# A change to a kernel

A Trainium2 kernel in raw Bass. Each change is traced through the code before it is run; then its result is given, and at the end why.

## The inputs

From the reference program:

~~~python
kernel_name = 'mk_decoder_postln_d1_seqx_r4_7a6ce6'
~~~

The reference program's inputs, by name, type and shape:

~~~text
x: float32 [4, 512, 256]
ctx_1024: float32 [4, 512, 256]
L0_attn_Wq: float32 [256, 256]
L0_attn_bq: float32 [256]
L0_attn_Wk: float32 [256, 256]
L0_attn_bk: float32 [256]
L0_attn_Wv: float32 [256, 256]
L0_attn_bv: float32 [256]
L0_attn_Wo: float32 [256, 256]
L0_attn_bo: float32 [256]
L0_xattn_Wq: float32 [256, 256]
L0_xattn_bq: float32 [256]
L0_xattn_Wk: float32 [256, 256]
L0_xattn_bk: float32 [256]
L0_xattn_Wv: float32 [256, 256]
L0_xattn_bv: float32 [256]
L0_xattn_Wo: float32 [256, 256]
L0_xattn_bo: float32 [256]
L0_ffn_gate_w: float32 [256, 8]
L0_ffn_gate_b: float32 [8]
L0_ffn_w1: float32 [8, 256, 1024]
L0_ffn_b1: float32 [8, 1024]
L0_ffn_w2: float32 [8, 1024, 256]
L0_ffn_b2: float32 [8, 256]
L0_ffn_ws1: float32 [256, 1024]
L0_ffn_bs1: float32 [1024]
L0_ffn_ws2: float32 [1024, 256]
L0_ffn_bs2: float32 [256]
~~~

## The kernel

This version passes the check below. Parts that the changes do not touch are left out, as marked.

~~~python
from contextlib import ExitStack
import concourse.bass as bass
from concourse import mybir
F = mybir.dt.float32
FR = mybir.dt.float32r
I32 = mybir.dt.int32
ACT = mybir.ActivationFunctionType
ALU = mybir.AluOpType
AX = mybir.AxisListType.X
P = 128
B, S, D = 4, 512, 256
T = B * S
NT = S // P
KD = D // P
E, HID = 8, 1024
# ... lines 16 to 19 left out
UNITS = 16
SCALE1 = 1.0 / 16.0
# ... lines 22 to 40 left out
def build(nc, x_d, xT_d, cT_d, w_d, brow_d, bcol_d, gate_w_d, gate_b_d,
          w1_d, b1T_d, w2_d, b2_d, ws1_d, bs1T_d, ws2_d, bs2_d, out_d):
    ctx = ExitStack()
    with ctx:
        def sb(name, shape, dt=F, stack=ctx):
            return stack.enter_context(nc.sbuf_tensor(name, shape, dt))
# ... lines 47 to 50 left out
        X = sb("X", [P, B * NT, D])
        ident = sb("ident", [P, P])
        zero = sb("zero", [P, 1, 1])
        causal = sb("causal", [P, P])
        brow = sb("brow", [P, 3, D])
        bcol = sb("bcol", [P, 5, KD])
        logits = sb("logits", [P, B * NT, E])
        half_pow = sb("half_pow", [P, NT])
        stats = sb("stats", [P, NT, 6])
        mv = sb("mv", [P, NT, 2])
# ... lines 61 to 67 stand in the diff
        W_s = [sb("w1_s", [P, 4, 2, KD, D], FR, att)]
        q_stack = sb("q_stack", [P, HEADS, S], FR, att)
        W_s.append(sb("w2_s", [P, 4, 2, KD, D], FR, att))
        k_stack = sb("k_stack", [P, HEADS // 2, S], FR, att)
        a_s = sb("a_s", [P, 2, KD, S], FR, att)
        c_s = sb("c_s", [P, 2, KD, S], FR, att)
# ... lines 74 to 106 stand in the diff
        att.close()
        EW = 2 * KD * HID
# ... lines 109 to 155 left out
        mean_f = sb("mean_f", [P, B, NT, 2], F, fin)
        var_f, rstd_f, bias_f = (sb(n, [P, B, NT], F, fin) for n in ("var_f", "rstd_f", "bias_f"))
# ... lines 158 to 166 stand in the diff
          g_ps g_out lg_ps lg_out lgT_ps lgT_out
          ws_in we_in eb_in r_step r_exp r_exp_in r_ps table_ready slots_ready
# ... lines 169 to 178 left out
        def mm3(pe, out, lhs, rhs, first=True, last=True, check=False):
# ... lines 180 to 184 left out
        def _(sp):
            for i in range(4):
                sp.dma_start(raw1[:, i, :, :], w_d[i].rearrange("(k p) n -> p k n", p=P)).then_inc(s["w1_in"], 16)
            sp.dma_start(x_raw[:, :, :], xT_d[:, 0:S].rearrange("(k p) t -> p k t", p=P)).then_inc(s["x_raw_in"], 16)
# ... lines 189 to 195 stand in the diff
                sp.dma_start(X[:, NT * b:NT * b + NT, :],
                             x_d[b * S:(b + 1) * S, :].rearrange("(n p) d -> p n d", p=P)).then_inc(s["x_in"], 16)
            sp.dma_start(c_raw[:, :, :], cT_d[:, 0:S].rearrange("(k p) t -> p k t", p=P)).then_inc(s["c_raw_in"], 16)
            sp.wait_ge(s["pad_set"], 4)
            sp.dma_start(slot_rows[:, 0:D].rearrange("(i p) d -> p i d", p=P),
                         attn[:, 0:1, :].broadcast_to([P, TILES, D])).then_inc(s["pad_out"], 16)
            sp.dma_start(slot_rows[:, D:].rearrange("(i p) d -> p i d", p=P), pad_end[:, :, :]).then_inc(s["pad_out"], 16)
# ... lines 203 to 295 left out
        def _(pool):
# ... lines 297 to 304 left out
            nc.gpsimd.memset(zero[:, :, :], 0.0).then_inc(s["zeroed"], 1)
            pool.wait_ge(s["zeroed"], 1)
            split(a_s, x_raw, (("x_raw_in", 16),), "xa_hi", "xa_lo", 0)
            nc.gpsimd.memset(ident[:, :], 0.0).then_inc(s["consts"], 1)
            nc.gpsimd.memset(causal[:, :], 0.0).then_inc(s["consts"], 1)
            nc.gpsimd.memset(half_pow[:, :], -0.5).then_inc(s["consts"], 1)
            pool.wait_ge(s["consts"], 3)
            nc.gpsimd.affine_select(out=ident[:, :], in_=ident[:, :], compare_op=ALU.not_equal, fill=1.0,
# ... lines 313 to 318 stand in the diff
            pool.wait_ge(s["pad_set"], 3)
            nc.gpsimd.tensor_copy(pad_end[:, :, 0], pad_no[:, :]).then_inc(s["pad_set"], 1)
            pool.wait_ge(s["w2_in"], 16 * 4)
            for i in range(4):
                nc.gpsimd.tensor_copy(W_s[1][:, i, 0, :, :], raw2[:, i, :, :]).then_inc(s["wsplit_hi"], 1)
            for i in range(4):
                pool.wait_ge(s["wsplit_hi"], i + 1)
                nc.gpsimd.tensor_tensor(W_s[1][:, i, 1, :, :], raw2[:, i, :, :],
                                        W_s[1][:, i, 0, :, :].bitcast(F), ALU.subtract).then_inc(s["wsplit"], 1)
            pool.wait_ge(s["b_in"], 64)
            pool.wait_ge(s["x_in"], 16 * B)
            pool.wait_ge(s["bvo"], 1)
            for b in range(B):
                Xb = X[:, NT * b:NT * b + NT, :]
                nc.gpsimd.tensor_tensor(Xb, Xb, brow[:, 0:1, :].broadcast_to([P, NT, D]), ALU.add)\
                    .then_inc(s["xbo"], 1)
            nc.gpsimd.memset(q_stack[:, :, :].bitcast(F), 0.0).then_inc(s["masks"], 1)
            nc.gpsimd.memset(mx[:, :, :, :], -NEG).then_inc(s["masks"], 1)
            pool.wait_ge(s["wsplit"], 4)
            nc.gpsimd.memset(v_aug[:, :, :, :], 0.0).then_inc(s["masks"], 1)
# ... lines 339 to 354 stand in the diff
                if not first:
# ... lines 356 to 396 left out
            nc.gpsimd.tensor_copy(tile_no[:, :], table[:, :]).then_inc(s["consts2"], 1)
# ... lines 398 to 428 left out
            for b in range(B):
                Xb = X[:, NT * b:NT * b + NT, :]
# ... lines 431 to 453 left out
        def _(act):
            def copy(out, in_, name):
                nc.scalar.activation(out, in_, ACT.Copy).then_inc(s[name], 1)
            def copy_bias(out, in_, bias, name):
                nc.scalar.activation(out, in_, ACT.Identity, bias=bias).then_inc(s[name], 1)
            def glue_and_attention1(g, n):
# ... lines 460 to 462 left out
                if n is not None:
                    for j in range(4):
                        act.wait_ge(s["qk1_ps"], 4 * n + j + 1)
                        copy_bias((q1_s, c_s)[j // 2][:, 0, j % 2, :], ps[:, 4 + j, :],
                                  bcol[:, j // 2, j % 2:j % 2 + 1], "qk1_hi")
                    for j in range(2):
                        act.wait_ge(s["v1_ps"], 2 * n + j + 1)
                        copy(v_s[:, 0, 2 * j:2 * j + 2, :], ps[:, j, :].rearrange("p (n d) -> p n d", n=2), "v1_hi")
                if g is not None:
                    act.wait_ge(s["at_ps"], g + 1)
                    copy(a_s[:, 0, :, :], ps[:, 2:4, :], "at_hi")
# ... lines 474 to 484 stand in the diff
                    expo(1)
                    turned(0)
                    expo(2)
                    turned(1)
# ... lines 489 to 498 stand in the diff
                    for p in range(PAIRS):
                        act.wait_ge(stacked[p], 16 * PAIR_DMAS * 2 * b)
# ... lines 501 to 506 stand in the diff
                            act.wait_ge(s["v2_ps"], 2 * b + i + 1)
                            copy(v_wait[:, 2 * i:2 * i + 2, :], ps[:, 4 + i, :].rearrange("p (n d) -> p n d", n=2), "v2_out")
            def half(a, c, free):
                if c is not None:
                    for u in range(UNITS):
                        m, i = u // 2, (u // 2) % NT
                        w = 2 * P * len(side_blocks(i))
                        bank = 2 if a is None and u % 2 else 4
                        at = 2 * UNITS * c + 2 * u
                        act.wait_ge(s["b_ps"], at + 1)
                        if m >= 2:
                            act.wait_ge(s["pv_done"], 8 * c + m - 1)
                        nc.scalar.activation(pT[:, m % 2, u % 2, 0:2 * P], ps[:, bank, 256:512], ACT.Exp, scale=SCALE2)\
                            .then_inc(s["b_exp"], 1)
                        act.wait_ge(s["b_ps"], at + 2)
                        nc.scalar.activation(pT[:, m % 2, u % 2, 2 * P:2 * P + w], ps[:, bank + 1, 0:w], ACT.Exp,
                                             scale=SCALE2).then_inc(s["b_exp"], 1)
                        if u == 9:
                            out_local(c, 0)
                    out_local(c, 1)
                if a is not None:
                    if free:
                        act.wait_ge(s["aug_in"], 64 * a)
                    act.wait_ge(s["augT_ps"], a + 1)
                    copy(augT[:, :], ps[0:4 * HALF, 2, :], "augT_out")
# ... lines 532 to 534 left out
            def local_weight(c, h):
                nc.scalar.activation(wloc[:, :, :], dloc[:, h, :, :], ACT.Exp, scale=-SCALE2).then_inc(s["w_exp"], 1)
            def body(b, first, last):
                half(2 * b, None if first else 2 * b - 1, not first)
                glue_and_attention1(None if first else b - 1, None if last else b + 1)
                half(2 * b + 1, 2 * b, True)
                if not first:
# ... lines 542 to 557 stand in the diff
                act.wait_ge(s["sxT_ps"], c + 1)
                if not first:
                    act.wait_ge(s["sx_lo"], c)
                copy(xT_full[:, :, :], ps[:, 7, :].rearrange("p (k t) -> p k t", k=KD), "sxT_out")
            def shared_gelu(c, first=False):
                for j in range(NH // 2):
# ... lines 564 to 566 left out
                    for i in range(2):
                        last = nc.scalar.activation(h_full[:, 2 * j + i, :], ps[:, j, i * CT:(i + 1) * CT], ACT.Gelu,
                                                    bias=b1T[:, 2 * j + i:2 * j + i + 1])
                    last.then_inc(s["sh_out"], 1)
            act.wait_ge(s["lgT_out"], B)
            act.wait_ge(s["x_kept"], 2 * B)
# ... lines 573 to 629 left out
            for b in range(B):
                act.wait_ge(s["f_bias"], b + 1)
                for n in range(NT):
                    last = nc.scalar.activation(fo[:, b, n, :], fo[:, b, n, :], ACT.Identity,
                                                scale=rstd_f[:, b, n:n + 1], bias=bias_f[:, b, n:n + 1])
                last.then_inc(s["f_out"], 1)
        @block.vector
        def _(dve):
            def lo_of(out, full, hi, name):
                nc.vector.tensor_tensor(out, full, hi.bitcast(F), ALU.subtract).then_inc(s[name], 1)
            def lo_of_bias(out, full, bias, hi, name):
                nc.vector.scalar_tensor_tensor(out=out, in0=full, scalar=bias, in1=hi.bitcast(F),
                                               op0=ALU.add, op1=ALU.subtract).then_inc(s[name], 1)
# ... lines 643 to 685 stand in the diff
                    combine(2 * g + 1, 1)
                if n is not None:
                    for j in range(4):
                        dve.wait_ge(s["qk1_hi"], 4 * n + j + 1)
# ... lines 690 to 692 left out
                    for j in range(2):
                        dve.wait_ge(s["v1_hi"], 2 * n + j + 1)
                        lo_of(v_s[:, 1, 2 * j:2 * j + 2, :], ps[:, j, :].rearrange("p (n d) -> p n d", n=2),
                              v_s[:, 0, 2 * j:2 * j + 2, :], "v1_lo")
                if g is not None:
                    dve.wait_ge(s["at_hi"], g + 1)
# ... lines 699 to 775 stand in the diff
                        k0, nb = max(n - 1, 0), 3 if 0 < n < NT - 1 else 2
                        r0 = k0 - n + 1
                        dve.wait_ge(s["a_ps"], UNITS * a + u + 1)
# ... lines 779 to 788 stand in the diff
                    dve.wait_ge(s["a_red"], UNITS * a + UNITS)
                    nc.vector.tensor_reduce(ncross[:, :, :], mx[:, :, :, :], AX, ALU.min).then_inc(s["aug_step"], 1)
                    dve.wait_ge(s["aug_step"], at + 1)
                    nc.vector.tensor_tensor(dloc[:, h, :, :], mx[:, :, :, 1], ncross[:, :, :], ALU.subtract)
                    nc.vector.tensor_copy(aug[:, :, 0, :], ncross[:, :, :]).then_inc(s["aug_step"], 1)
                    dve.wait_ge(s["aug_step"], at + 2)
                    nc.vector.tensor_tensor(aug[:, :, 1, :], ncross[:, :, :], aug[:, :, 0, :].bitcast(F), ALU.subtract)
                    nc.vector.tensor_copy(aug[:, :, 2, :], dloc[:, h, :, :]).then_inc(s["aug_step"], 1)
                    dve.wait_ge(s["aug_step"], at + 3)
                    nc.vector.tensor_tensor(aug[:, :, 3, :], dloc[:, h, :, :], aug[:, :, 2, :].bitcast(F), ALU.subtract)\
                        .then_inc(s["aug_ready"], 1)
                elif c is not None:
                    out_cross(c, 0)
                if c is not None:
                    out_cross(c, 1)
            def combine(c, h):
# ... lines 805 to 809 left out
                at = 6 * c
                k = [0]
                def link(ins):
                    k[0] += 1
                    ins.then_inc(s["cb_step"], 1)
                    dve.wait_ge(s["cb_step"], at + k[0])
# ... lines 816 to 826 left out
                link(nc.vector.tensor_tensor(av, part(0, 0, DH),
                                             cw[:, 1, :, :].unsqueeze(3).broadcast_to([P, NT, HALF, DH]), ALU.mult))
                nc.vector.tensor_tensor(av, av, cmb[:, :, :, :], ALU.add).then_inc(s["cb_out"], 1)
# ... lines 830 to 844 stand in the diff
            with dve.Fori(1, B - 1) as b:
                body(b, False, False)
# ... lines 847 to 853 stand in the diff
                ins.then_inc(s["r_step"], 1)
# ... lines 855 to 992 left out
            def bias(b):
                dve.wait_ge(s["f_pow"], b + 1)
                nc.vector.scalar_tensor_tensor(out=bias_f[:, b, :], in0=mean_f[:, b, :, 0], scalar=-1.0,
                                               in1=rstd_f[:, b, :], op0=ALU.mult, op1=ALU.mult).then_inc(s["f_bias"], 1)
# ... lines 997 to 1002 left out
        def _(pe):
            def keep_clock(n, w=None, bank=5):
                w = W_s[1][:, 0, 0, :, :].rearrange("p k n -> p (k n)") if w is None else w
                for _ in range(n):
                    nc.tensor.matmul(ps[:, bank, :], w[:, 0:P], w, start=True, stop=True)
# ... lines 1008 to 1015 stand in the diff
                        m = mm3(pe, ps[:, bank + n // 2, (n % 2) * D:(n % 2 + 1) * D],
                                lambda l: src[:, l, k, n * P:(n + 1) * P], lambda l: w[:, i, l, k, :],
# ... lines 1018 to 1020 left out
            def glue_and_attention1(g, n, cg, cn):
# ... lines 1022 to 1026 left out
                if n is not None:
                    if isinstance(n, int) and n == 0:
                        pe.wait_ge(s["w1_in"], 64)
# ... lines 1030 to 1033 left out
                        m.then_inc(s["wvo_ps"], 1)
                        pe.wait_ge(s["b_in"], 64)
                        for k in range(KD):
# ... lines 1037 to 1043 stand in the diff
                            m = mm3(pe, ps[:, 4 + j, :], lambda l: w[:, j // 2, l, k, (j % 2) * P:(j % 2 + 1) * P],
                                    lambda l: a_s[:, l, k, :], k == 0, k == KD - 1)
                        m.then_inc(s["qk1_ps"], 1)
                if g is not None:
# ... lines 1048 to 1079 stand in the diff
                        m.then_inc(s["pt_ps"], 1)
                    for i in range(NT):
# ... lines 1082 to 1108 stand in the diff
                    pe.wait_ge(s["wsplit"], 4)
                else:
# ... lines 1111 to 1126 stand in the diff
                    for k in range(KD):
# ... lines 1128 to 1138 stand in the diff
            def half(a, c, ha, hc, full):
                def pv_local(m):
# ... lines 1141 to 1166 left out
                for u in range(UNITS):
# ... lines 1168 to 1180 left out
                    if c is not None:
                        g, i, p = u // 8, (u // 2) % NT, hc * (HALF // 2) + 2 * (u // 8) + u % 2
                        bank = 2 if a is None and u % 2 else 4
# ... lines 1184 to 1210 left out
            def turn_out(c):
                pe.wait_ge(s["oc_out"], 2 * c + 2)
                pe.wait_ge(s["os_out"], 2 * c + 2)
                for n in range(NT):
                    for k in range(2):
                        for g in range(2):
                            m = nc.tensor.transpose(ps[:, n, (2 * k + g) * P:(2 * k + g + 1) * P],
                                                    oT[:, g, k, n * P:(n + 1) * P], ident[:, :])
                m.then_inc(s["cb_ps"], 1)
            def body(b, first, last):
                half(2 * b, None if first else 2 * b - 1, 0, 1, not first)
                pe.wait_ge(s["augT_out"], 2 * b + 1)
                glue_and_attention1(None if first else b - 1, None if last else b + 1, 2 * b, 2 * b + 1)
                pe.wait_ge(s["v_set"], b + 1)
                half(2 * b + 1, 2 * b, 1, 0, not first)
                if not last:
# ... lines 1227 to 1237 stand in the diff
            body(0, True, False)
            with pe.Fori(1, B - 1) as b:
                body(b, False, False)
# ... lines 1241 to 1247 stand in the diff
                    pe.wait_ge(s["sxT_out"], c)
# ... lines 1249 to 1253 left out
            def shared_hidden(c, first=False):
                pe.wait_ge(s["sx_lo"], c + 1)
                for j in range(NH // 2):
                    if not first:
                        pe.wait_ge(s["sh_out"], 4 * c + j - 3)
                    for i in range(2):
                        for k in range(KD):
                            at = k * HID + (2 * j + i) * P
# ... lines 1262 to 1264 left out
            def shared_output(c, first=False):
                if not first:
                    pe.wait_ge(s["sy_out"], c)
                for h in range(NH):
                    if h % (NH // 2) == 0:
                        pe.wait_ge(s["sh_lo"], 2 * c + h // (NH // 2) + 1)
                    at = KD * HID + h * D
# ... lines 1272 to 1383 left out
def kernel(**inputs):
# ... lines 1385 to 1388 left out
    lay = {"x": a["x"].reshape(T, D), "xT": a["x"].reshape(T, D).T, "cT": a["ctx_1024"].reshape(T, D).T}
    for n in _WEIGHTS:
        lay[n] = a[n].T if "xattn" in n or n == "L0_attn_Wv" else a[n]
# ... lines 1392 to 1398 stand in the diff
    lay["bs1T"] = a["L0_ffn_bs1"].reshape(NH, P).T
    arrays = {f"in_{n}": np.ascontiguousarray(v) for n, v in lay.items()}
# ... lines 1401 to 1407 left out
~~~

## The check

Each version is built for the chip and then run in the instruction-level simulator with its race detector on. The run must end, and the outputs must be finite and agree with the reference within bounds. A version can fail by a data race, a semaphore race, a deadlock, NaN or inf, wrong values, a read of memory that it has not written, or a refusal by the build. The simulator fills memory that was never written with NaN and refuses most reads of bytes that still belong to an earlier tile.

## Change 1, to the kernel above

~~~diff
--- before.py
+++ after.py
@@ -61,7 +61,7 @@
         rstd = sb("rstd", [P, NT])
         var_eps = sb("var_eps", [P, NT])
         gate_w = sb("gate_w", [P, KD, E])
-        gate_b = sb("gate_b", [E, 1])
+        gate_b = sb("gate_b", [P, 1])
         pad_no = sb("pad_no", [P, TILES], I32)
         pad_end = sb("pad_end", [P, TILES, 2])
         att = ExitStack()
@@ -74,33 +74,35 @@
         q_s = sb("q_s", [P, KD, 2, S], FR, att)
         k_s = sb("k_s", [P, KD, 2, S], FR, att)
         v_s = sb("v_s", [P, 2, NT, D], FR, att)
-        pT_s = sb("pT_s", [P, 2, NT, S], FR, att)
+        pT_s = sb("pT_s", [P, 2, NT * (NT + 1) // 2, P], FR, att)
+        mask_s = sb("mask_s", [P, 2, P], FR, att)
         aug = sb("aug", [P, NT, 4, HALF], FR, att)
         augT = sb("augT", [4 * HALF, S], FR, att)
         x_raw = sb("x_raw", [P, KD, S], F, att)
         c_raw = sb("c_raw", [P, KD, S], F, att)
         v_wait = c_raw[:, :, :].rearrange("p k t -> p (k t)").rearrange("p (n d) -> p n d", n=NT)
-        res = sb("res", [P, NT, D], F, att)
+        res = sb("res", [P, 2, NT, D], F, att)
         v_aug = sb("v_aug", [P, NT, HEADS, 32], F, att)
         pT = sb("pT", [P, 2, 2, 768], F, att)
         probs = pT[:, :, :, :].rearrange("p a b c -> p (a b c)")[:, 0:NT * S].rearrange(
             "p (n k) -> p n k", n=NT)
+        pT_flat = pT[:, :, :, :].rearrange("p a b c -> p (a b c)")
+        x2T = pT_flat[:, 0:KD * S].rearrange("p (k t) -> p k t", k=KD)
+        lgT = pT_flat[:, KD * S:KD * S + P]
         raw2 = v_aug[:, :, :, :].rearrange("p a b c -> p (a b c)").rearrange(
             "p (w k n) -> p w k n", w=4, k=KD)
         attn = sb("attn", [P, NT, D], F, att)
-        lgT = attn[:, :, :].rearrange("p n d -> p (n d)")[0:E, 0:S]
         mx = sb("mx", [P, NT, HALF, 3], F, att)
         ncross = sb("ncross", [P, NT, HALF], F, att)
         dloc = sb("dloc", [P, 2, NT, HALF], F, att)
         wloc = sb("wloc", [P, NT, HALF], F, att)
         cw = sb("cw", [P, 4, NT, HALF], F, att)
         cmb = sb("cmb", [P, NT, HALF, DH], F, att)
-        nmax = sb("nmax", [P, 2, NT], F, att)
+        nmax = sb("nmax", [P, NT], F, att)
         den = sb("den", [P, 2, NT], F, att)
         turned = ExitStack()
         oT = sb("oT", [P, 2, 2, S], F, turned)
         oT_flat = oT[:, :, :, :].rearrange("p a b c -> p (a b c)")
-        x2T = oT_flat[:, 0:KD * S].rearrange("p (k t) -> p k t", k=KD)
         raw1 = oT_flat[:, 0:4 * KD * D].rearrange("p (w k n) -> p w k n", w=4, k=KD)
         turned.close()
         q1_s = sb("q1_s", [P, 2, KD, S], FR, att)
@@ -158,9 +160,9 @@
         fo = sb("fo", [P, B, NT, D], F, fin)
         fin.close()
         ps = ctx.enter_context(nc.psum_tensor("ps", [P, 8, 512], F))
-        names = """x_in w1_in w2_in w1_hi w1_lo wvo_ps bvo_ps bvo b_in x_raw_in c_raw_in wsplit wsplit_hi consts consts2 masks xbo pad_set pad_out
-          xa_hi xa_lo qk1_ps qk1_hi qk1_lo v1_ps v1_hi v1_lo s1_ps s1_step s1_max s1_exp p1_step p1_norm
-          pt_ps pt_hi pt_lo w1_ps ln_step ln_pow ln_out x_kept zeroed k_ones
+        names = """x_in w1_in w2_in w1_hi w1_lo wvo_ps bvo_ps bvo bq_set b_in x_raw_in c_raw_in wsplit wsplit_hi consts consts2 masks xbo pad_set pad_out
+          xa_hi xa_lo qk1_ps qk1_hi qk1_lo v1_ps v1_hi v1_lo s1_ps s1_max s1_exp p1_den
+          pt_ps pt_hi pt_lo w1_ps ln_res ln_step ln_pow ln_out x_kept zeroed k_ones
           x1_ps x1_hi x1_lo ctx_hi ctx_lo qk2_ps qk2_hi qk2_lo aug_in v_set
           a_ps a_red aug_step aug_ready augT_ps augT_out b_ps b_exp pv_done oc_out os_out
           cb_ps w_exp cb_step cb_out v2_ps v2_out at_ps at_hi at_lo w2_ps
@@ -189,7 +191,7 @@
             sp.dma_start(bcol[:, :, :].rearrange("p i k -> p (i k)"), bcol_d).then_inc(s["b_in"], 16)
             sp.dma_start(brow[:, :, :], brow_d.partition_broadcast(P)).then_inc(s["b_in"], 16)
             sp.dma_start(gate_w[:, :, :], gate_w_d.rearrange("(k p) e -> p k e", p=P)).then_inc(s["b_in"], 16)
-            sp.dma_start(gate_b[:, :], gate_b_d.rearrange("(e o) -> e o", o=1)).then_inc(s["b_in"], 16)
+            sp.dma_start(gate_b[:, :], gate_b_d.rearrange("(p o) -> p o", o=1)).then_inc(s["b_in"], 16)
             for i in range(4):
                 sp.dma_start(raw2[:, i, :, :], w_d[4 + i].rearrange("(k p) n -> p k n", p=P)).then_inc(s["w2_in"], 16)
             for b in range(B):
@@ -313,6 +315,9 @@
                                     base=0, pattern=[[-1, P]], channel_multiplier=1).then_inc(s["consts"], 1)
             nc.gpsimd.affine_select(out=causal[:, :], in_=causal[:, :], compare_op=ALU.is_ge, fill=NEG,
                                     base=0, pattern=[[-1, P]], channel_multiplier=1).then_inc(s["consts"], 1)
+            pool.wait_ge(s["consts"], 5)
+            nc.gpsimd.tensor_copy(mask_s[:, 0, :], ident[:, :]).then_inc(s["consts"], 1)
+            nc.gpsimd.tensor_copy(mask_s[:, 1, :], causal[:, :]).then_inc(s["consts"], 1)
             nc.gpsimd.memset(attn[:, 0, :], 0.0).then_inc(s["pad_set"], 1)
             nc.gpsimd.memset(pad_end[:, :, :], 0.0).then_inc(s["pad_set"], 1)
             nc.gpsimd.iota(pad_no[:, :], pattern=[[P, TILES]], base=2 * T, channel_multiplier=1).then_inc(s["pad_set"], 1)
@@ -339,16 +344,16 @@
             pool.wait_ge(s["masks"], 3)
             nc.gpsimd.memset(v_aug[:, :, :, DH:DH + 1], 1.0).then_inc(s["masks"], 1)
             def norm_pow(c):
-                pool.wait_ge(s["ln_step"], 4 * c + 4)
+                pool.wait_ge(s["ln_step"], 3 * c + 3)
                 nc.gpsimd.tensor_tensor(rstd[:, :], var_eps[:, :], half_pow[:, :], ALU.pow).then_inc(s["ln_pow"], 1)
             def keep(b, c, bias):
                 pool.wait_ge(s["ln_out"], c + 1)
                 Xb = X[:, bass.ts(b, NT), :]
                 if bias:
-                    nc.gpsimd.tensor_tensor(Xb, res[:, :, :], brow[:, 2:3, :].broadcast_to([P, NT, D]), ALU.add)\
+                    nc.gpsimd.tensor_tensor(Xb, res[:, 0, :, :], brow[:, 2:3, :].broadcast_to([P, NT, D]), ALU.add)\
                         .then_inc(s["x_kept"], 1)
                 else:
-                    nc.gpsimd.tensor_copy(Xb, res[:, :, :]).then_inc(s["x_kept"], 1)
+                    nc.gpsimd.tensor_copy(Xb, res[:, 1, :, :]).then_inc(s["x_kept"], 1)
             def body(b, first, last):
                 if not last:
                     split(a_s, x_raw, (("x_raw_in", 16 * b + 32), ("qk2_ps", 4 * b + 4)), "xa_hi", "xa_lo", b + 1)
@@ -474,11 +479,12 @@
                 def expo(i):
                     act.wait_ge(s["s1_max"], NT * n + i + 1)
                     w = (i + 1) * P
-                    nc.scalar.activation(probs[:, i, 0:w], ps[:, 4 + i, 0:w], ACT.Exp, bias=nmax[:, 1, i:i + 1],
-                                         scale=SCALE1, accum_out=den[:, 0, i:i + 1]).then_inc(s["s1_exp"], 1)
+                    nc.scalar.activation(probs[:, i, 0:w], ps[:, 4 + i, 0:w], ACT.Exp, bias=nmax[:, i:i + 1],
+                                         accum_out=den[:, 0, i:i + 1]).then_inc(s["s1_exp"], 1)
                 def turned(i):
                     act.wait_ge(s["pt_ps"], NT * n + i + 1)
-                    copy(pT_s[:, 0, 0:i + 1, i * P:(i + 1) * P],
+                    at = i * (i + 1) // 2
+                    copy(pT_s[:, 0, at:at + i + 1, :],
                          ps[:, PT_BANK[i], 0:(i + 1) * P].rearrange("p (j q) -> p j q", q=P), "pt_hi")
                 if n is not None:
                     expo(0)
@@ -489,10 +495,10 @@
                     expo(3)
                     turned(2)
                     turned(3)
-                if g is not None:
-                    act.wait_ge(s["g_ps"], g + 1)
-                    copy(x2T, ps[:, 2:4, :], "g_out")
-            def project2(b, first):
+            def gate_rows(g, bank):
+                act.wait_ge(s["g_ps"], g + 1)
+                copy(x2T, ps[:, bank:bank + 2, :], "g_out")
+            def project2(b, first, g):
                 act.wait_ge(s["x1_ps"], b + 1)
                 copy(a_s[:, 0, :, :], ps[:, 4:6, :], "x1_hi")
                 if not first:
@@ -501,6 +507,8 @@
                 for j, (dst, blk) in enumerate(((k_s, 0), (q_s, 0), (k_s, 1), (q_s, 1))):
                     act.wait_ge(s["qk2_ps"], 4 * b + j + 1)
                     copy_bias(dst[:, blk, 0, :], ps[:, 7 - j % 2, :], bcol[:, 4 - j % 2, blk:blk + 1], "qk2_hi")
+                    if j == 0 and g is not None:
+                        gate_rows(g, 0)
                     if j == 1:
                         act.wait_ge(s["ctx_lo"], b + 1)
                         for i in range(2):
@@ -542,16 +550,20 @@
                     act.wait_ge(s["cb_out"], 2 * b)
                 local_weight(2 * b, 0)
                 if not last:
-                    project2(b + 1, False)
+                    project2(b + 1, False, None if first else b - 1)
+                else:
+                    gate_rows(b - 1, 0)
             act.wait_ge(s["b_in"], 64)
+            act.wait_ge(s["bq_set"], 1)
             glue_and_attention1(None, 0)
-            project2(0, True)
+            project2(0, True, None)
             body(0, True, False)
             with act.Fori(1, B - 1) as b:
                 body(b, False, False)
             body(B - 1, False, True)
             half(None, 2 * B - 1, True)
             glue_and_attention1(B - 1, None)
+            gate_rows(B - 1, 2)
             def x_rows(c):
                 nc.scalar.activation(xs[:, :, :], X[:, bass.ds(2 * c, 2), :], ACT.Copy).then_inc(s["sx_out"], 1)
             def x_turned(c, first=False):
@@ -643,43 +655,58 @@
             dve.wait_ge(s["w1_in"], 64)
             qk = raw1[:, 0:2, :, :].rearrange("p w k n -> p w (k n)")
             qk_hi = W_s[0][:, 0:2, 0, :, :].rearrange("p w k n -> p w (k n)")
-            nc.vector.tensor_copy(qk_hi, qk).then_inc(s["w1_hi"], 1)
-            dve.wait_ge(s["w1_hi"], 1)
-            lo_of(W_s[0][:, 0:2, 1, :, :].rearrange("p w k n -> p w (k n)"), qk, qk_hi, "w1_lo")
+            for i, scale in enumerate((SCALE1, 1.0)):
+                nc.vector.tensor_scalar(qk_hi[:, i, :], qk[:, i, :], scale, None, ALU.mult).then_inc(s["w1_hi"], 1)
+            for i, scale in enumerate((SCALE1, 1.0)):
+                dve.wait_ge(s["w1_hi"], i + 1)
+                nc.vector.scalar_tensor_tensor(out=W_s[0][:, i, 1, :, :].rearrange("p k n -> p (k n)"), in0=qk[:, i, :],
+                                               scalar=scale, in1=qk_hi[:, i, :].bitcast(F),
+                                               op0=ALU.mult, op1=ALU.subtract).then_inc(s["w1_lo"], 1)
+            dve.wait_ge(s["b_in"], 64)
+            nc.vector.tensor_scalar(bcol[:, 0, :], bcol[:, 0, :], SCALE1, None, ALU.mult).then_inc(s["bq_set"], 1)
             dve.wait_ge(s["wvo_ps"], 1)
             vo_hi = W_s[0][:, 2, 0, :, :].rearrange("p k n -> p (k n)")
             nc.vector.tensor_copy(vo_hi, ps[:, 0, :]).then_inc(s["w1_hi"], 1)
-            dve.wait_ge(s["w1_hi"], 2)
+            dve.wait_ge(s["w1_hi"], 3)
             lo_of(W_s[0][:, 2, 1, :, :].rearrange("p k n -> p (k n)"), ps[:, 0, :], vo_hi, "w1_lo")
             dve.wait_ge(s["bvo_ps"], 1)
             nc.vector.tensor_tensor(brow[:, 0, :], ps[:, 1, 0:D], brow[:, 0, :], ALU.add).then_inc(s["bvo"], 1)
             nc.vector.memset(k_stack[96:P, :, :].bitcast(F), 1.0).then_inc(s["k_ones"], 1)
-            def norm_stats(c):
-                at = 4 * c
+            def norm_stats(c, slot):
+                at = 3 * c
+                dve.wait_ge(s["ln_res"], c + 1)
+                for n in range(NT):
+                    last = nc.vector.bn_stats(stats[:, n, :], res[:, slot, n, :])
+                last.then_inc(s["ln_step"], 1)
                 dve.wait_ge(s["ln_step"], at + 1)
-                for n in range(NT):
-                    last = nc.vector.bn_stats(stats[:, n, :], res[:, n, :])
-                last.then_inc(s["ln_step"], 1)
-                dve.wait_ge(s["ln_step"], at + 2)
                 nc.vector.memset(var_eps[:, :], 0.0)
                 for n in range(NT):
                     last = nc.vector.bn_aggr(mv[:, n, :], stats[:, n, :])
                 last.then_inc(s["ln_step"], 1)
-                dve.wait_ge(s["ln_step"], at + 3)
+                dve.wait_ge(s["ln_step"], at + 2)
                 nc.vector.tensor_scalar(var_eps[:, :], mv[:, :, 1], EPS, None, ALU.add).then_inc(s["ln_step"], 1)
-            def norm_apply(c):
+            def norm_apply(c, slot):
                 dve.wait_ge(s["ln_pow"], c + 1)
                 for n in range(NT):
-                    last = nc.vector.tensor_scalar(res[:, n, :], res[:, n, :], mv[:, n, 0:1], rstd[:, n:n + 1],
+                    last = nc.vector.tensor_scalar(res[:, slot, n, :], res[:, slot, n, :], mv[:, n, 0:1], rstd[:, n:n + 1],
                                                    ALU.subtract, ALU.mult)
                 last.then_inc(s["ln_out"], 1)
-            def residual(b, banks, name):
+            def residual2(b):
                 for j in range(2):
-                    dve.wait_ge(s[name], 2 * b + j + 1)
-                    last = nc.vector.tensor_tensor(res[:, 2 * j:2 * j + 2, :],
-                                                   ps[:, banks + j, :].rearrange("p (n d) -> p n d", n=2),
+                    dve.wait_ge(s["w2_ps"], 2 * b + j + 1)
+                    last = nc.vector.tensor_tensor(res[:, 1, 2 * j:2 * j + 2, :],
+                                                   ps[:, 2 + j, :].rearrange("p (n d) -> p n d", n=2),
                                                    X[:, bass.ds(NT * b + 2 * j, 2), :], ALU.add)
-                last.then_inc(s["ln_step"], 1)
+                last.then_inc(s["ln_res"], 1)
+            def residual1(b):
+                dve.wait_ge(s["p1_den"], b + 1)
+                for i in range(NT):
+                    if i % 2 == 0:
+                        dve.wait_ge(s["w1_ps"], 2 * b + i // 2 + 1)
+                    last = nc.vector.scalar_tensor_tensor(
+                        out=res[:, 0, i, :], in0=ps[:, i // 2, (i % 2) * D:(i % 2 + 1) * D], scalar=den[:, 1, i:i + 1],
+                        in1=X[:, bass.ds(NT * b + i, 1), :].rearrange("p o d -> p (o d)"), op0=ALU.mult, op1=ALU.add)
+                last.then_inc(s["ln_res"], 1)
             def glue_and_attention1(g, n, cg, cn):
                 first = isinstance(n, int) and n == 0
                 if g is not None:
@@ -699,77 +726,61 @@
                     lo_of(a_s[:, 1, :, :], ps[:, 2:4, :], a_s[:, 0, :, :], "at_lo")
                 def maximum(i):
                     dve.wait_ge(s["s1_ps"], NT * n + i + 1)
-                    diag = ps[:, 4 + i, i * P:(i + 1) * P]
-                    nc.vector.tensor_tensor(diag, diag, causal[:, :], ALU.add).then_inc(s["s1_step"], 1)
-                    dve.wait_ge(s["s1_step"], 2 * (NT * n + i) + 1)
-                    nc.vector.tensor_reduce(nmax[:, 0, i:i + 1], ps[:, 4 + i, 0:(i + 1) * P], AX, ALU.max, negate=True)\
-                        .then_inc(s["s1_step"], 1)
-                    dve.wait_ge(s["s1_step"], 2 * (NT * n + i) + 2)
-                    nc.vector.tensor_scalar(nmax[:, 1, i:i + 1], nmax[:, 0, i:i + 1], SCALE1, None, ALU.mult)\
+                    nc.vector.tensor_reduce(nmax[:, i:i + 1], ps[:, 4 + i, 0:(i + 1) * P], AX, ALU.max, negate=True)\
                         .then_inc(s["s1_max"], 1)
-                def normalise(i):
-                    dve.wait_ge(s["s1_exp"], NT * n + i + 1)
-                    nc.vector.reciprocal(den[:, 1, i:i + 1], den[:, 0, i:i + 1]).then_inc(s["p1_step"], 1)
-                    dve.wait_ge(s["p1_step"], NT * n + i + 1)
-                    w = (i + 1) * P
-                    nc.vector.tensor_scalar(probs[:, i, 0:w], probs[:, i, 0:w], den[:, 1, i:i + 1], None, ALU.mult)\
-                        .then_inc(s["p1_norm"], 1)
                 def turned(i):
                     dve.wait_ge(s["pt_hi"], NT * n + i + 1)
-                    lo_of(pT_s[:, 1, 0:i + 1, i * P:(i + 1) * P],
+                    at = i * (i + 1) // 2
+                    lo_of(pT_s[:, 1, at:at + i + 1, :],
                           ps[:, PT_BANK[i], 0:(i + 1) * P].rearrange("p (j q) -> p j q", q=P),
-                          pT_s[:, 0, 0:i + 1, i * P:(i + 1) * P], "pt_lo")
+                          pT_s[:, 0, at:at + i + 1, :], "pt_lo")
                 if n is not None:
-                    if first:
-                        dve.wait_ge(s["consts"], 5)
                     maximum(0)
                     maximum(1)
-                    normalise(0)
                     maximum(2)
-                    normalise(1)
                     turned(0)
                     maximum(3)
-                    normalise(2)
                     turned(1)
-                    normalise(3)
+                if g is not None:
+                    dve.wait_ge(s["x_kept"], cg if cn is None else cg - 1)
+                    residual2(g)
+                if n is not None:
                     turned(2)
                     turned(3)
-                if g is not None:
-                    dve.wait_ge(s["x_kept"], cg)
-                    residual(g, 2, "w2_ps")
-                    norm_stats(cg)
-                    norm_apply(cg)
-                if n is not None:
+                    dve.wait_ge(s["s1_exp"], NT * n + NT)
+                    nc.vector.reciprocal(den[:, 1, :], den[:, 0, :]).then_inc(s["p1_den"], 1)
                     if first:
                         dve.wait_ge(s["xbo"], B)
+                    elif g is None:
+                        dve.wait_ge(s["x_kept"], cn)
                     else:
-                        dve.wait_ge(s["x_kept"], cn)
-                    if g is not None:
-                        dve.wait_ge(s["g_ps"], g + 1)
-                    residual(n, 0, "w1_ps")
-                if g is not None:
-                    dve.wait_ge(s["lg_ps"], g + 1)
-                    nc.vector.tensor_scalar(lgT, ps[0:E, 4, :], gate_b[:, 0:1], None, ALU.add).then_inc(s["lg_out"], 1)
-            def gates(b):
+                        dve.wait_ge(s["x_kept"], cn - 1)
+                    residual1(n)
+            def gate_logits(g, bank):
+                dve.wait_ge(s["lg_ps"], g + 1)
+                nc.vector.tensor_scalar(lgT, ps[:, bank, 0:P], gate_b[:, 0:1], None, ALU.add).then_inc(s["lg_out"], 1)
+            def gates(b, bank):
                 dve.wait_ge(s["lgT_ps"], b + 1)
                 nc.vector.tensor_copy(logits[:, bass.ts(b, NT), :],
-                                      ps[:, 6, 0:NT * E].rearrange("p (n e) -> p n e", e=E)).then_inc(s["lgT_out"], 1)
+                                      ps[:, bank, P:2 * P].rearrange("p (n e) -> p n e", e=32)[:, :, 0:E]).then_inc(s["lgT_out"], 1)
             def project2(b, g, c):
                 dve.wait_ge(s["x1_hi"], b + 1)
                 lo_of(a_s[:, 1, :, :], ps[:, 4:6, :], a_s[:, 0, :, :], "x1_lo")
-                if g is not None:
-                    gates(g)
                 for j, (t, blk) in enumerate(((k_s, 0), (q_s, 0), (k_s, 1), (q_s, 1))):
                     dve.wait_ge(s["qk2_hi"], 4 * b + j + 1)
                     lo_of_bias(t[:, blk, 1, :], ps[:, 7 - j % 2, :], bcol[:, 4 - j % 2, blk:blk + 1], t[:, blk, 0, :], "qk2_lo")
+                    if j == 0 and g is not None:
+                        gate_logits(g, 3)
                     if j == 1 and c is not None:
                         if g is None:
                             dve.wait_ge(s["pad_out"], 32)
+                        else:
+                            gates(g, 3)
                         combine(c, 0)
             def out_cross(c, g):
                 dve.wait_ge(s["pv_done"], 8 * c + 4 * g + 4)
                 nc.vector.tensor_copy(oT[:, g, 1, :], ps[:, 7, :]).then_inc(s["os_out"], 1)
-            def half(a, c, h, norm=None):
+            def half(a, c, h, norms=()):
                 if a is not None:
                     for u in range(UNITS):
                         p, n = u // NT, u % NT
@@ -779,10 +790,11 @@
                         nc.vector.tensor_reduce(mx[:, n, 2 * p:2 * p + 2, r0:r0 + nb],
                                                 ps[:, 2 * (u % 2):2 * (u % 2) + 2, 0:nb * P].rearrange("p h (b k) -> p h b k", k=P),
                                                 AX, ALU.max, negate=True).then_inc(s["a_red"], 1)
-                        if u == 1 and norm is not None:
-                            norm_stats(norm)
-                        if u == 3 and norm is not None:
-                            norm_apply(norm)
+                        for k, (ln, slot) in enumerate(norms):
+                            if u == 1 + 3 * k:
+                                norm_stats(ln, slot)
+                            if u == 3 + 3 * k:
+                                norm_apply(ln, slot)
                         if u == 9 and c is not None:
                             out_cross(c, 0)
                     at = 3 * a
@@ -830,15 +842,16 @@
             def body(b, first, last):
                 half(2 * b, None if first else 2 * b - 1, 0)
                 glue_and_attention1(None if first else b - 1, None if last else b + 1, 2 * b, 2 * b + 1)
-                half(2 * b + 1, 2 * b, 1, None if last else 2 * b + 1)
+                half(2 * b + 1, 2 * b, 1, (() if first else ((2 * b, 1),)) + (() if last else ((2 * b + 1, 0),)))
                 if not last:
                     project2(b + 1, None if first else b - 1, 2 * b)
                 else:
-                    gates(b - 1)
+                    gate_logits(b - 1, 3)
+                    gates(b - 1, 3)
                     combine(2 * b, 0)
             glue_and_attention1(None, 0, None, 0)
-            norm_stats(0)
-            norm_apply(0)
+            norm_stats(0, 0)
+            norm_apply(0, 0)
             project2(0, None, None)
             dve.wait_ge(s["masks"], 2)
             body(0, True, False)
@@ -847,7 +860,10 @@
             body(B - 1, False, True)
             half(None, 2 * B - 1, 1)
             glue_and_attention1(B - 1, None, 2 * B - 1, None)
-            gates(B - 1)
+            norm_stats(2 * B - 1, 1)
+            norm_apply(2 * B - 1, 1)
+            gate_logits(B - 1, 4)
+            gates(B - 1, 4)
             k = [0]
             def link(ins):
                 k[0] += 1
@@ -1008,8 +1024,10 @@
             def turn(bank, src, name):
                 for n in range(NT):
                     for k in range(KD):
-                        m = nc.tensor.transpose(ps[:, bank + k, n * P:(n + 1) * P], src[:, n, k * P:(k + 1) * P], ident[:, :])
+                        m = nc.tensor.transpose(ps[:, bank + k, n * P:(n + 1) * P], src(n)[:, k * P:(k + 1) * P], ident[:, :])
                 m.then_inc(s[name], 1)
+            def rows_of_res(slot):
+                return lambda n: res[:, slot, n, :]
             def rows_of(bank, src, w, i, name):
                 for n in range(NT):
                     for k in range(KD):
@@ -1037,7 +1055,7 @@
                             m = nc.tensor.matmul(ps[:, 1, 0:D], bcol[:, 2, k:k + 1].broadcast_to([P, P]),
                                                  raw1[:, 3, k, :], start=k == 0, stop=k == KD - 1)
                         m.then_inc(s["bvo_ps"], 1)
-                        pe.wait_ge(s["w1_lo"], 1)
+                        pe.wait_ge(s["w1_lo"], 2)
                     pe.wait_ge(s["xa_lo"], n + 1)
                     for j in range(4):
                         for k in range(KD):
@@ -1048,32 +1066,33 @@
                     pe.wait_ge(s["cb_out"], 2 * g + 2)
                 if n is not None:
                     if isinstance(n, int) and n == 0:
-                        pe.wait_ge(s["w1_lo"], 2)
+                        pe.wait_ge(s["w1_lo"], 3)
                         pe.wait_ge(s["bvo"], 1)
                     rows_of(0, a_s, w, 2, "v1_ps")
                 if g is not None:
-                    turn(2, attn, "at_ps")
+                    turn(2, lambda r: attn[:, r, :], "at_ps")
                     if n is None:
                         keep_clock(WARM // 2)
                 if n is not None:
                     pe.wait_ge(s["qk1_lo"], 4 * n + 4)
+                    if isinstance(n, int) and n == 0:
+                        pe.wait_ge(s["consts"], 7)
                     for i in range(NT):
                         wd = max(i + 1, 2) * P
                         for k in range(KD):
                             m = mm3(pe, ps[:, 4 + i, 0:wd], lambda l: q1_s[:, l, k, i * P:(i + 1) * P],
                                     lambda l: c_s[:, l, k, 0:wd], k == 0, k == KD - 1)
-                        m.then_inc(s["s1_ps"], 1)
+                        nc.tensor.matmul(ps[:, 4 + i, i * P:(i + 1) * P], mask_s[:, 0, :], mask_s[:, 1, :],
+                                         start=False, stop=True, skip_group_check=True).then_inc(s["s1_ps"], 1)
                 if g is not None:
                     pe.wait_ge(s["at_lo"], g + 1)
                     rows_of(2, a_s, W_s[1], 3, "w2_ps")
                     if n is None:
                         keep_clock(WARM)
                 if n is not None:
-                    if isinstance(n, int) and n == 0:
-                        pe.wait_ge(s["consts"], 5)
                     pe.wait_ge(s["v1_lo"], 2 * n + 2)
                     for i in range(NT):
-                        pe.wait_ge(s["p1_norm"], NT * n + i + 1)
+                        pe.wait_ge(s["s1_exp"], NT * n + i + 1)
                         for j in range(i + 1):
                             m = nc.tensor.transpose(ps[:, PT_BANK[i], j * P:(j + 1) * P], probs[:, i, j * P:(j + 1) * P],
                                                     ident[:, :])
@@ -1082,27 +1101,25 @@
                         pe.wait_ge(s["pt_lo"], NT * n + i + 1)
                         for j in range(i + 1):
                             m = mm3(pe, ps[:, i // 2, (i % 2) * D:(i % 2 + 1) * D],
-                                    lambda l: pT_s[:, l, j, i * P:(i + 1) * P], lambda l: v_s[:, l, j, :], j == 0, j == i)
+                                    lambda l: pT_s[:, l, i * (i + 1) // 2 + j, :], lambda l: v_s[:, l, j, :], j == 0, j == i)
                         if i % 2:
                             m.then_inc(s["w1_ps"], 1)
                     if g is None:
                         keep_clock(WARM, w[:, 0, 0, :, :].rearrange("p k n -> p (k n)"))
-                if g is not None:
-                    pe.wait_ge(s["ln_out"], cg + 1)
-                    turn(2, res, "g_ps")
-                if g is not None:
-                    pe.wait_ge(s["g_out"], g + 1)
-                    for k in range(KD):
-                        m = nc.tensor.matmul(ps[0:E, 4, :], gate_w[:, k, :], x2T[:, k, :], start=k == 0, stop=k == KD - 1)
-                    m.then_inc(s["lg_ps"], 1)
                 if n is not None:
-                    pe.wait_ge(s["ln_step"], 4 * cn + 1)
-                if g is not None:
-                    pe.wait_ge(s["lg_out"], g + 1)
-            def gates(b):
-                for i in range(NT):
-                    m = nc.tensor.transpose(ps[:, 6, i * E:(i + 1) * E], lgT[:, i * P:(i + 1) * P], ident[0:E, 0:E])
-                m.then_inc(s["lgT_ps"], 1)
+                    pe.wait_ge(s["ln_res"], cn + 1)
+                elif cg is not None:
+                    pe.wait_ge(s["ln_res"], cg + 1)
+            def gate_logits(g, bank):
+                pe.wait_ge(s["g_out"], g + 1)
+                for k in range(KD):
+                    for n in range(NT):
+                        m = nc.tensor.matmul(ps[32 * n:32 * n + E, bank, 0:P], gate_w[:, k, :], x2T[:, k, n * P:(n + 1) * P],
+                                             start=k == 0, stop=k == KD - 1, skip_group_check=True)
+                m.then_inc(s["lg_ps"], 1)
+            def gates(g, bank):
+                pe.wait_ge(s["lg_out"], g + 1)
+                nc.tensor.transpose(ps[:, bank, P:2 * P], lgT, ident[:, :]).then_inc(s["lgT_ps"], 1)
             def project2(b, cn, c, g):
                 w = W_s[1]
                 if c is None:
@@ -1111,16 +1128,14 @@
                     pe.wait_ge(s["oc_out"], 2 * c + 2)
                     pe.wait_ge(s["os_out"], 2 * c + 2)
                 pe.wait_ge(s["ln_out"], cn + 1)
-                turn(4, res, "x1_ps")
+                turn(4, rows_of_res(0), "x1_ps")
                 if g is not None:
-                    gates(g)
+                    turn(0, rows_of_res(1), "g_ps")
                 for j, blk in enumerate((0, 0, 1, 1)):
                     if j == 0:
                         pe.wait_ge(s["ctx_lo"], b + 1)
                     if j == 1:
                         pe.wait_ge(s["x1_lo"], b + 1)
-                        if g is not None:
-                            pe.wait_ge(s["lgT_out"], g + 1)
                     if j >= 2:
                         pe.wait_ge(s["qk2_lo"], 4 * b + j - 1)
                     src = (c_s, a_s)[j % 2]
@@ -1128,11 +1143,16 @@
                         m = mm3(pe, ps[:, 7 - j % 2, :], lambda l: w[:, 1 - j % 2, l, k, blk * P:(blk + 1) * P],
                                 lambda l: src[:, l, k, :], k == 0, k == KD - 1)
                     m.then_inc(s["qk2_ps"], 1)
-                    if j == 0 and c is not None:
-                        pe.wait_ge(s["augT_out"], c + 2)
-                        turn_out(c)
+                    if j == 0 and g is not None:
+                        gate_logits(g, 3)
                     if j == 1:
                         rows_of(4, c_s, w, 2, "v2_ps")
+                        if g is not None:
+                            gates(g, 3)
+                            pe.wait_ge(s["lgT_out"], g + 1)
+                        if c is not None:
+                            pe.wait_ge(s["augT_out"], c + 2)
+                            turn_out(c)
                 pe.wait_ge(s["v2_out"], 2 * b + 2)
                 keep_clock(WARM)
                 pe.wait_ge(s["qk2_lo"], 4 * b + 4)
@@ -1227,11 +1247,14 @@
                     project2(b + 1, 2 * b + 1, 2 * b, None if first else b - 1)
                 else:
                     pe.wait_ge(s["oc_out"], 4 * b + 2)
-                    gates(b - 1)
+                    pe.wait_ge(s["ln_out"], 2 * b + 1)
+                    turn(0, rows_of_res(1), "g_ps")
+                    gate_logits(b - 1, 3)
+                    gates(b - 1, 3)
+                    pe.wait_ge(s["lgT_out"], b)
                     pe.wait_ge(s["augT_out"], 2 * b + 2)
                     turn_out(2 * b)
                     keep_clock(WARM_B)
-                    pe.wait_ge(s["lgT_out"], b)
                 pe.wait_ge(s["cb_out"], 2 * b + 1)
             glue_and_attention1(None, 0, None, 0)
             project2(0, 0, None, None)
@@ -1241,7 +1264,10 @@
             body(B - 1, False, True)
             half(None, 2 * B - 1, 0, 1, True)
             glue_and_attention1(B - 1, None, 2 * B - 1, None)
-            gates(B - 1)
+            pe.wait_ge(s["ln_out"], 2 * B)
+            turn(2, rows_of_res(1), "g_ps")
+            gate_logits(B - 1, 4)
+            gates(B - 1, 4)
             def turn_chunk(c, first=False):
                 pe.wait_ge(s["sx_out"], c + 1)
                 if not first:
@@ -1392,7 +1418,10 @@
     lay["brow"] = np.stack([a["L0_attn_bo"], a["L0_xattn_bv"], a["L0_xattn_bo"]])
     lay["bcol"] = np.stack([a[n] for n in ("L0_attn_bq", "L0_attn_bk", "L0_attn_bv", "L0_xattn_bq", "L0_xattn_bk")])
     lay["bcol"] = lay["bcol"].reshape(5 * KD, P).T
-    lay["gate_w"], lay["gate_b"] = a["L0_ffn_gate_w"], a["L0_ffn_gate_b"]
+    lay["gate_w"] = a["L0_ffn_gate_w"]
+    lay["gate_b"] = np.zeros((P // 32, 32), np.float32)
+    lay["gate_b"][:, 0:E] = a["L0_ffn_gate_b"]
+    lay["gate_b"] = lay["gate_b"].reshape(P)
     lay["w1"], lay["w2"], lay["b2"] = a["L0_ffn_w1"], a["L0_ffn_w2"], a["L0_ffn_b2"]
     lay["b1T"] = a["L0_ffn_b1"].reshape(E * NH, P).T
     lay["ws1"], lay["ws2"], lay["bs2"] = a["L0_ffn_ws1"], a["L0_ffn_ws2"], a["L0_ffn_bs2"]
~~~

### Trace

1. Hunks in order.
 - SBUF: `gate_b` becomes [P,1]; `pT_s` is packed into 10 blocks; `mask_s` is new; `res` gets two slots; `x2T` and `lgT` move into `pT`; `nmax` loses its second row.
 - Names: `bq_set`, `ln_res`, `p1_den` come in; `s1_step`, `p1_step`, `p1_norm` go.
 - SP: `gate_b` loads 128 rows. Pool: `mask_s` copies, `norm_pow` on `3 * c + 3`, `keep` picks a slot.
 - ACT: `expo` drops its scale, `turned` is packed, `gate_rows` is separate, `bq_set` is awaited.
 - DVE: Wq and bq scaled by 1/16, `residual1`/`residual2`, two norms inside `half`, gate work in `project2`.
 - PE: causal mask by matmul, transposes gated by `s1_exp`, gate logits at 32-row offsets in bank 3 (4 at the end), `turn_out` later.
 - Host: padded `gate_b`.

2. Space. `pT_s` goes from 4096 to 2560 words (-6144 B); `mask_s` adds 1024 B, `res` adds 4096 B, `nmax` loses 16 B. The net is -1040 B. `x2T` takes words 0..1023 and `lgT` 1024..1151 of 3072 in `pT`. Both fit.

3. Is the scaled Wq ready and right? Two hi writes give `w1_hi` 1, 2; each lo waits for `i + 1`; PE waits for `w1_lo` 2 before the qk matmuls and 3 before v. The vo copy then waits for `w1_hi` 3. The bias scaling waits for `b_in` 64 (four DMAs) and ACT waits for `bq_set`. DVE's later bias reads follow `qk1_hi`, which ACT raises after `bq_set`. PE reads `bcol[:, 2]`, other bytes. 1/16 is exact, so the scores equal the old ones times `SCALE1`.

4. Does the mask matmul add or overwrite? `mm3` with `k == 0` first covers `0:wd` and sets the bits; `start=False` then adds, as the Trainium skill's PSUM page states for written columns. ident.T @ causal is causal. Pool waits for `consts` 5, then two copies make 7, and PE waits for 7 ahead of both mask and first `ident` use. Pool reaches these copies without a printed wait on PE scores. The removed DVE `consts` wait guarded only a read that is gone.

5. Normalisation after PV. `den[:, 0]` is complete at `s1_exp` 4n+4; the reciprocal raises `p1_den`, awaited as `b + 1`. `residual1` computes PV/den + X with one PSUM input and a [P,1] scalar. This is the same algebra, and `brow` already sits in X.

6. Are transposes into `PT_BANK[i]` safe without `p1_norm`? Formerly normalise(2) came after DVE `turned(0)` and normalise(3) after `turned(1)`; now PE waits only for `s1_exp` i+1. ACT issues `turned(0)` before `expo(2)`, so ACT's reads still precede; DVE's lo reads do not. This matters only if `PT_BANK` repeats a bank. Score bank 4+j with j ≤ i is free at that count. The constant's line is left out, so a residual risk stays open.

7. Norm counts. The initial glue gives `ln_res` 1. Body 0: cn=1 gives 2, norm (1,0). Body 1: residual2 gives 3, residual1 gives 4, norms (2,1) at u=1,3 and (3,0) at u=4,6. Body 3: cg=6 gives 7. Final: cg=7 gives 8. `norm_stats` waits for c+1 each time. Three `ln_step` per norm match `3 * c + 3`. `var_eps` for the second norm is overwritten only after `ln_pow` of the first; `rstd` is rewritten only after `ln_step` counts issued behind the first apply.

8. Slot reuse. Body 1: residual2 waits for `x_kept` cg-1=1; slot 1 has no earlier user, and X of block 0 was kept by norm 0. Body 2: `x_kept` 3 covers norm 2, which used slot 1, and norm 1, which produced X of block 1. residual1 in body 2 waits for 4, covering norm 3 in slot 0. Body 0 waits for cn=1, covering norm 0. The final one waits for 7, covering norm 6. PE's transposes of a slot precede the later `w2_ps`/`w1_ps` on PE, whose matmuls complete in order.

9. Can Pool deadlock? `norm_pow(2b)` is now satisfied only inside DVE `half(2b+1)`, and PE enters that half after `v_set` b+1. If Pool raised `v_set` after `keep(b-1, 2b)`, a cycle would close. The order in Pool's body is left out (356 to 396); the printed lines neither show the cycle nor exclude it.

10. `project2` handshake, middle trip b=1 (g=0, project 2). PE: turn(4), turn(0) raising `g_ps` 1, the j=0 matmul, wait for `g_out` 1. ACT: `x1_hi`, j=0 copy, then `gate_rows`, which raises `g_out`. PE: logits raise `lg_ps`. DVE: j=0 lo, then `lgT`, `lg_out`. PE: j=1 and v2, then wait for `lg_out`, transpose, `lgT_ps`. DVE: j=1 lo, `gates`, `lgT_out`; PE then waits for `augT_out` and runs `turn_out`; DVE runs `combine`. j=2 needs `qk2_lo` 4b+1 and j=3 needs 4b+2, both before `combine`. It closes without a cycle.

11. Banks. Before turn(0), PE waited for `os_out` 2c+2; `out_cross(c, 1)` follows all 16 `a_red`, so banks 0 to 3 are read out. In the last body that wait is absent, but PE's body waits for `augT_out` right after `half`, so the aug transposes belong to `half`; they need `aug_ready`, which follows `a_red`. Bank 2 is read by ACT's augT copy, while turn(0) and logits use 0, 1 and 3. `turn_out` comes after `augT_out` and `lgT_out`. At the end, banks 2 and 3 were read by residual2 before `ln_out` 8, and the next PE phase follows `sx_out`, behind ACT's wait for `lgT_out` B.

12. Gate matmuls: M=8 at partitions 0, 32, 64, 96. Each k=0 start clears its own quadrant only, so interleaving k outer, n inner keeps every sum. Column tiles at these starts are legal by the Trainium skill's TensorE page. DVE reads all 128 rows, including 24 per quadrant not written here; bank 3 holds older score output on every partition in those columns, bank 4 the older `v2_ps` output, so the data is finite. In the transpose these rows reach only columns e ≥ 8, and `[:, :, 0:E]` drops them. Host padding puts the bias at 32n+e.

13. `pT` aliases. `x2T` is written after `g_ps`, behind every PV read on PE. `lgT` follows `lg_ps`. The next ACT write into `pT` follows later PE scores, after PE's wait for `lgT_out`. In the last body the same wait stands before `turn_out`.

14. Weighing. Counts, slots, banks and aliases close. Two points rest on absent lines: `PT_BANK` repeating a bank (a race), ranked first, and Pool's order around `v_set` (a deadlock). Neither is shown. The riskiest new access is the full-height read of the bank holding four 8-row logit strips, closed by the older finite contents and the `0:E` slice. The forecast is that the version passes.

Verdict before the run: it passes the check (chance of passing: 71 in 100).

### Result

The version passed the check. It also gave the right result on a Trainium2 chip.

## Why change 1 passed

A near version deadlocked:

~~~text
DeadlockException: Deadlock detected!
simulate(): machine quiescent with 64 timeline(s) still parked — deadlock:
  core 0 I-1513: parked on SemWait { wait: SyncWait { sync_type: semaphore, id: 159, ant_name: Some("s_b_ps"), wait_mode: sem_ge_imm, wait_value: Some(193), wait_reg: None }, receive_overhead_ns: 8 }
  core 0 I-3148: parked on SemWait { wait: SyncWait { sync_type: semaphore, id: 153, ant_name: Some("s_a_ps"), wait_mode: sem_ge_imm, wait_value: Some(113), wait_reg: None }, receive_overhead_ns: 7 }
[cut]
~~~

From that version to this one:

~~~diff
--- before.py
+++ after.py
@@ -743,5 +743,5 @@
                     turned(1)
                 if g is not None:
-                    dve.wait_ge(s["x_kept"], cg if n is None else cg - 1)
+                    dve.wait_ge(s["x_kept"], cg if cn is None else cg - 1)
                     residual2(g)
                 if n is not None:
@@ -1109,8 +1109,6 @@
                 if n is not None:
                     pe.wait_ge(s["ln_res"], cn + 1)
-                elif g is not None:
-                    pe.wait_ge(s["ln_out"], cg + 1)
-                    turn(2, rows_of_res(1), "g_ps")
-                    gate_logits(g, 4)
+                elif cg is not None:
+                    pe.wait_ge(s["ln_res"], cg + 1)
             def gate_logits(g, bank):
                 pe.wait_ge(s["g_out"], g + 1)
@@ -1267,4 +1265,7 @@
             half(None, 2 * B - 1, 0, 1, True)
             glue_and_attention1(B - 1, None, 2 * B - 1, None)
+            pe.wait_ge(s["ln_out"], 2 * B)
+            turn(2, rows_of_res(1), "g_ps")
+            gate_logits(B - 1, 4)
             gates(B - 1, 4)
             def turn_chunk(c, first=False):
~~~

The riskiest place is the last body, b = B-1 = 3. There the glue call has g=2, n=None, cg=6, cn=7, and norm 6 has moved out of the glue: DVE runs it inside `half(2b+1)`, `norm_stats` at u=1 and `norm_apply` at u=3. PE feeds that half with `a_ps`.

So of DVE's results PE may wait after the glue only for something DVE gives before the half. `pe.wait_ge(s["ln_res"], cg + 1)` does this: count 7 comes from `residual2(2)`, which DVE runs in its glue.

The near version had `elif g is not None:` with `pe.wait_ge(s["ln_out"], cg + 1)`, also 7. That needs norm 6, hence `a_ps` from a PE phase not yet reached. The message fits: `s_a_ps` 113 is 16·7+0+1, DVE's first wait of half 7, and `s_b_ps` 193 is 32·6+1, ACT's first wait of the same phase. PE's own parked wait is in the cut part; `ln_out` 7 is likely.

Now PE waits for `ln_out` 7 only after that half, and for `ln_out` 2B after the final glue, where DVE calls `norm_stats(2 * B - 1, 1)` with no half between. The rule, that an engine must not wait for a result needing its own later work, follows from the code's program order and the message.

The trace in hindsight. The forecast was right. Step 7 decided most: "Body 3: cg=6 gives 7" supplies the count PE needs, but no step tested that PE's wait after the last glue avoids norm 6; the real danger was closed only in part. Step 9 says norm_pow(2b) is satisfied "only inside DVE half(2b+1)"; at b=0 norm 0 runs before `body(0, True, False)`. Step 3 says the vo copy waits for `w1_hi` 3; the copy waits for `wvo_ps` and raises `w1_hi` to 3, and the lo after it waits for that count. The other counts recount correctly.
The pass settles step 9's doubt about a cycle through `v_set`, and, for this simulator run, step 6's doubt about `PT_BANK`; both rested on left-out lines. Step 11's claim that the last aug transposes lie within `half`, and step 12's on bank 4's old contents, also rest on left-out lines.

To carry over. When a norm moves from a glue phase into a later loop fed by PE, recheck each PE wait after the glue, above all in the last body, and ask whether its count needs PE work still to come.
